# A change to a kernel

A Trainium2 kernel in Tile. Each change is traced through the code before it is run; then its result is given, and at the end why.

## The inputs

From the reference program:

~~~python
kernel_name = 'mk_recurrent_d4_jaxref_r8_752bb3'
~~~

The reference program's inputs, by name, type and shape:

~~~text
L0_attn_query: float32 [4, 1024, 128]
L0_attn_in_proj_w: float32 [384, 128]
L0_attn_out_proj_w: float32 [128, 128]
L0_ffn_W_r: float32 [128, 128]
L0_ffn_W_k: float32 [128, 128]
L0_ffn_W_v: float32 [128, 128]
L0_ffn_mu_r: float32 [128]
L0_ffn_mu_k: float32 [128]
L1_attn_Wq: float32 [128, 128]
L1_attn_bq: float32 [128]
L1_attn_Wk: float32 [128, 128]
L1_attn_bk: float32 [128]
L1_attn_Wv: float32 [128, 128]
L1_attn_bv: float32 [128]
L1_attn_Wo: float32 [128, 128]
L1_attn_bo: float32 [128]
L1_ffn_Wg: float32 [128, 8]
L1_ffn_bg: float32 [8]
L1_ffn_W1: float32 [8, 128, 256]
L1_ffn_b1: float32 [8, 256]
L1_ffn_W2: float32 [8, 256, 128]
L1_ffn_b2: float32 [8, 128]
L2_attn_Wq: float32 [128, 128]
L2_attn_bq: float32 [128]
L2_attn_Wk: float32 [128, 128]
L2_attn_bk: float32 [128]
L2_attn_Wv: float32 [128, 128]
L2_attn_bv: float32 [128]
L2_attn_Wo: float32 [128, 128]
L2_attn_bo: float32 [128]
L2_attn_W1: float32 [128, 512]
L2_attn_b1: float32 [512]
L2_attn_W2: float32 [512, 128]
L2_attn_b2: float32 [128]
L2_attn_g1: float32 [128]
L2_attn_beta1: float32 [128]
L2_attn_g2: float32 [128]
L2_attn_beta2: float32 [128]
L2_ffn_gate_w: float32 [128, 8]
L2_ffn_gate_b: float32 [8]
L2_ffn_w1: float32 [8, 128, 512]
L2_ffn_b1: float32 [8, 512]
L2_ffn_w2: float32 [8, 512, 128]
L2_ffn_b2: float32 [8, 128]
L3_attn_ln_w: float32 [128]
L3_attn_ln_b: float32 [128]
L3_attn_in_proj_w: float32 [644, 128]
L3_attn_conv_w: float32 [384, 4]
L3_attn_conv_b: float32 [384]
L3_attn_dt_bias: float32 [4]
L3_attn_A_log: float32 [4]
L3_attn_Dvec: float32 [4]
L3_attn_rms_w: float32 [256]
L3_attn_out_proj_w: float32 [128, 256]
L3_ffn_wqkv: float32 [2, 128, 1536]
L3_ffn_q_scale: float32 [2, 64]
L3_ffn_k_scale: float32 [2, 64]
L3_ffn_wo: float32 [2, 512, 128]
L3_ffn_ln_g: float32 [2, 128]
L3_ffn_ln_b: float32 [2, 128]
L3_ffn_w1: float32 [2, 128, 682]
L3_ffn_b1: float32 [2, 682]
L3_ffn_w2: float32 [2, 341, 128]
L3_ffn_b2: float32 [2, 128]
~~~

## The kernel

This version passes the check below. Parts that the changes do not touch are left out, as marked.

~~~python
import math
from contextlib import ExitStack
import numpy as np
import concourse.bass as bass
import concourse.tile as tile
from concourse import mybir
from concourse._compat import with_exitstack
from concourse.masks import make_identity
F32 = mybir.dt.float32
BF16 = mybir.dt.bfloat16
AF = mybir.ActivationFunctionType
ALU = mybir.AluOpType
AX = mybir.AxisListType
PSUM = bass.MemoryType.PSUM
P = 128
B, T, C = 4, 1024, 128
NT = T // P
NTILE = B * NT
H, HD = 16, 8
CONTEXT = 250
E8 = 8
CAP = 80
# ... lines 23 to 25 left out
HID = 341
WINDOW = 64
class Ctx:
    pass
def _layernorm(k, src, dst):
    _layernorm_parts(k, src, dst)()
def _layernorm_parts(k, src, dst):
    nc, n = k.nc, src.shape[1]
    st = k.small.tile([P, n, 6], F32, tag="ln_st", name="ln_st")
    mv = k.small.tile([P, n, 2], F32, tag="ln_mv", name="ln_mv")
    for i in range(n):
        nc.vector.bn_stats(out=st[:, i, :], in_=src[:, i, :])
        nc.vector.bn_aggr(out=mv[:, i, :], in_=st[:, i, :])
    ve = k.small.tile([P, n], F32, tag="ln_ve", name="ln_ve")
    nc.vector.tensor_scalar_add(ve, mv[:, :, 1], EPS)
    rs = k.small.tile([P, n], F32, tag="ln_rs", name="ln_rs")
    nc.gpsimd.tensor_tensor(rs, ve, k.neghalf[:, :n], ALU.pow)
    def apply():
        for i in range(n):
            nc.vector.tensor_scalar(
                dst[:, i, :], src[:, i, :], mv[:, i, 0:1], rs[:, i : i + 1], ALU.subtract, ALU.mult
            )
    return apply
def _mm(k, *args, **kw):
    k.tc.keep_in_program_order(k.nc.tensor.matmul(*args, **kw))
def _tr(k, *args):
    k.tc.keep_in_program_order(k.nc.tensor.transpose(*args))
def _ps1(k, name, shape=(P, 512), dtype=F32):
    return k.ps.tile(list(shape), dtype, tag="s", name=name, bufs=3)
def _ps2(k, name):
    return k.ps.tile([P, 2, 512], F32, tag="m", name=name, bufs=2)
def _to_fm(k, src, dst, scale=None, bias=None):
    nc, n = k.nc, src.shape[1]
    ps = _ps1(k, "tr_ps", (P, 4, P))
    for i in range(n):
        _tr(k, ps[:, i, :], src[:, i, :], k.ident)
    flat = ps[:, :n, :].rearrange("p a b -> p (a b)")
    if scale is None:
        nc.scalar.copy(dst, flat)
    else:
        nc.vector.tensor_scalar(dst, flat, scale, bias, ALU.mult, ALU.add)
def _norm_steps(k, src, dst):
    held = {}
# ... lines 69 to 75 stand in the diff
    return [a0, a1, b0, b1]
def _fm_steps(k, src, xT, b, scale=None, bias=None):
    return [
# ... lines 79 to 92 stand in the diff
            step()
def _split(nc, eng, src, dst, tmp):
    eng.tensor_copy(dst[:, 0], src)
    eng.tensor_tensor(tmp, src, dst[:, 0], ALU.subtract)
    eng.tensor_copy(dst[:, 1], tmp)
    eng.tensor_tensor(dst[:, 2], tmp, dst[:, 1], ALU.subtract)
def _interleave(*streams):
    total = max(len(s) for s in streams)
    done = [0] * len(streams)
    for step in range(total):
        for i, s in enumerate(streams):
# ... lines 104 to 107 left out
def _attention(k, pool, mode, xT, w, out, rope=None):
    nc = k.nc
    scale = HD**-0.5
    dense = {}
# ... lines 112 to 120 left out
    def project(b):
        xb = xT[:, b, 1 : T + 1]
        steps = []
        va = dense["va", b] = with_sums[b % 2]
        def half(what, hf):
            cols = slice(512 * hf, 512 * hf + 512)
            def step():
                if hf == 0:
                    dense[what] = pool.tile([P, T], F32, tag="d", name=f"{what}d", bufs=2 if mode == "window" else 1)
# ... lines 130 to 179 left out
    def load(n):
        b, g = order[n]
        q9 = pool.tile([P, 4, T], BF16, tag="q9", name="q9", bufs=3)
        k9 = with_ones[n % 3]
        heads = slice(4 * g, 4 * g + 4)
        for r in range(3):
            rows = slice(24 * r, 24 * r + 24)
            nc.sync.dma_start(q9[rows], dense["q", b][:, heads, :])
            of = dense["k", b][8 * r : 8 * r + 8, heads, :].unsqueeze(0).to_broadcast([3, 8, 4, T])
            for s in range(3):
                nc.sync.dma_start(k9[24 * r + 8 * s : 24 * r + 8 * s + 8], of[s])
        units[n] = (q9, k9)
    def maxima(n):
        held = {}
        def tile_of(parts):
            def step():
# ... lines 196 to 236 left out
                of = flat[:, 0 : m * stride].rearrange("p (n c) -> p n c", n=m)[:, :, 0:width]
                nc.vector.tensor_reduce(neg[:, j0 : j0 + m, qt0], of, AX.X, ALU.max, negate=True)
            return step
        steps = []
# ... lines 241 to 251 left out
        def spread():
# ... lines 253 to 255 left out
            rows = pool.tile([12 * NT, P], BF16, tag="negr", name="negr", bufs=2)
# ... lines 257 to 263 left out
    for hf in range(2):
        for kt in range(NT):
            c0 = max(512 * hf, 0 if mode == "full" else kt * P)
            c1 = min(512 * hf + 512, (kt + 3) * P if mode == "window" else T)
            if c0 < c1:
                blocks[hf].append((kt, c0, c1 - c0))
    def keep(pt, step, base):
        nc.gpsimd.affine_select(
# ... lines 272 to 274 left out
            compare_op=ALU.is_ge,
            fill=0.0,
            base=base,
            channel_multiplier=-step,
        )
# ... lines 280 to 286 stand in the diff
            off = kt * P - c0
            def pair(p2):
                held[hf, n, p2] = pt = pool.tile([P, 2, 512], F32, tag="pt", name="pt", bufs=5)
                for j in (2 * p2, 2 * p2 + 1):
                    sc = ps1("sc")
                    matmul(
                        sc[:, :width],
                        lhsT=k9[0:75, j, kt * P : kt * P + P],
                        rhs=q9[0:75, j, c0 : c0 + width],
# ... lines 296 to 305 left out
        def values(hf, n):
            kt, c0, width = blocks[hf][n]
# ... lines 308 to 310 left out
            for j in range(4):
                v0 = (HD + 1) * (4 * g + j)
                matmul(
                    o[32 * j : 32 * j + 32, c0 - 512 * hf : c0 - 512 * hf + width],
                    lhsT=va[:, kt, v0 : v0 + 32],
# ... lines 316 to 318 left out
                    skip_group_check=True,
                )
            if n == len(blocks[hf]) - 1:
                os = pool.tile([P, 512], F32, tag="os", name="os", bufs=2)
                nc.vector.tensor_copy(os, held.pop(("o", hf)))
# ... lines 324 to 329 stand in the diff
            rec = pool.tile([P, 4, 4, 1], F32, tag="rec", name="rec", bufs=2)
            nc.vector.reciprocal(rec, ot[:, :, :, HD : HD + 1])
            nc.vector.tensor_tensor(
                at[:, 4 * hf : 4 * hf + 4, 4 * g : 4 * g + 4, :],
                ot[:, :, :, 0:HD],
                rec.to_broadcast([P, 4, 4, HD]),
# ... lines 336 to 338 left out
        steps = []
        pair = {}
        for i, hn in enumerate(blks):
            def first(hn=hn):
                pair[hn] = weights(*hn)
                pair[hn](0)
            def second(hn=hn, i=i):
                if i >= lag:
                    values(*blks[i - lag])
                pair.pop(hn)(1)
                if i > lag and blks[i - lag - 1][0] < blks[i - lag][0]:
                    normalize(0)
            steps += [first, second]
        return steps, [lambda i=i: values(*blks[i]) for i in range(-lag, 0)] + [lambda: normalize(1)]
    def finish(b):
        at = dense.pop(("at", b))
        def step(i):
            aT = pool.tile([P, 512], F32, tag="os", name="aT", bufs=2)
            ps = ps1("at_ps")
            for c in range(4):
                transpose(ps[:, c * P : c * P + P], at[:, 4 * i + c].rearrange("p h d -> p (h d)"), k.ident)
            nc.vector.tensor_copy(aT, ps)
            return aT
        def close(i, aT):
            wo = ps1("wo_ps")
# ... lines 364 to 366 left out
            of = wo.rearrange("p (a c) -> p a c", a=4)
            if "bo" in w:
                nc.vector.tensor_tensor(to, of, w["bo"].unsqueeze(1).to_broadcast([P, 4, P]), ALU.add)
            else:
                nc.vector.tensor_copy(to, of)
        held = {}
        return [
            lambda: held.update({0: step(0)}),
            lambda: held.update({1: step(1)}),
            lambda: close(0, held[0]),
            lambda: close(1, held[1]),
        ]
    order = [(b, g) for b in range(B) for g in range(4)]
    N = len(order)
    steps, ending = maxima(0)
    begin = project(0) + [lambda: load(0), lambda: load(1)] + steps + ending
# ... lines 383 to 395 stand in the diff
                last = ending[1]
                if n + 2 < N:
                    load(n + 2)
                    steps, ending = maxima(n + 2)
                    ahead += steps[: lead - 2] + [last] + steps[lead - 2 : lead]
                else:
                    ahead.append(last)
            weights, closing = attend(n)
            streams = [ahead, weights]
            if b + 1 < B and g < 3:
                if g == 0:
                    coming = project(b + 1)
                streams.append((coming[:3], coming[3:7], coming[7:])[g])
            if late:
                for i in range(lag + 1):
# ... lines 411 to 420 stand in the diff
            late = closing + (finish(b) if g == 3 else [])
        _run(late)
        return post(B - 1)
    return begin, rest
def _first_max(k, pool, lg, name):
    nc, n = k.nc, lg.shape[1]
    full = [P, n, E8]
    m = pool.tile([P, n, 1], F32, tag="fm_m", name="fm_m")
    nc.vector.tensor_reduce(m, lg, AX.X, ALU.max)
    eq = pool.tile(full, F32, tag="fm_eq", name="fm_eq")
    nc.vector.tensor_tensor(eq, lg, m.to_broadcast(full), ALU.is_equal)
    iota = k.iota8m.unsqueeze(1).to_broadcast(full)
    nc.vector.tensor_tensor(eq, eq, iota, ALU.mult)
    i = pool.tile([P, n, 1], F32, tag="fm_i", name="fm_i")
    nc.vector.tensor_reduce(i, eq, AX.X, ALU.min)
    oh = pool.tile(full, F32, tag=name, name=name)
    nc.vector.tensor_tensor(oh, i.to_broadcast(full), iota, ALU.is_equal)
    return oh, m
def _softmax8(k, pool, lg, m, scale):
    nc, n = k.nc, lg.shape[1]
    full = [P, n, E8]
    p = pool.tile(full, F32, tag="sm_p", name="sm_p")
    nc.vector.tensor_tensor(p, lg, m.to_broadcast(full), ALU.subtract)
    nc.scalar.activation(p, p, AF.Exp, scale=scale)
    z = pool.tile([P, n, 1], F32, tag="sm_z", name="sm_z")
    nc.vector.tensor_reduce(z, p, AX.X, ALU.add)
    nc.vector.reciprocal(z, z)
    nc.vector.tensor_tensor(p, p, z.to_broadcast(full), ALU.mult)
    return p
def _logits(k, lg, of, wg, bg):
    ps = _ps1(k, "rt_ps", (P, NT, E8))
# ... lines 452 to 454 left out
def _channel_mix(k, pool, w, mu_r, mu_k, n):
    nc, xT, g = k.nc, k.xT, k.xn
    b, o = n // 2, 512 * (n % 2)
    cur, prev = xT[:, b, o + 1 : o + 513], xT[:, b, o : o + 512]
    held = Ctx()
# ... lines 460 to 462 left out
        held.x = x = pool.tile([P, 2, 512], F32, tag="pt", name="xrk", bufs=5)
# ... lines 464 to 467 left out
        _mm(k, kp, lhsT=w["wk"], rhs=held.x[:, 1, :], start=True, stop=True)
        held.y = y = pool.tile([P, 2, 512], F32, tag="pt", name="kr", bufs=5)
# ... lines 470 to 472 left out
        held.rv = _ps2(k, "rv")
# ... lines 474 to 484 left out
def _silu_steps(k, batches):
    g = k.xn
    return [
        lambda a=slice(b * NT, b * NT + NT): k.nc.scalar.activation(g[:, a, :], g[:, a, :], AF.Silu)
        for b in batches
    ]
def _moe(k, pool, wp, t, gates, eb1, eb2, b):
    nc, xT, g = k.nc, k.xT, k.xn
    ews, hs = {}, {}
    def fetch(e):
        ews[e] = ew = wp.tile([P, 512], F32, tag="ew", name="ew", bufs=3)
        nc.sync.dma_start(ew[:, 0:256], t["e1w1"][:, e])
        nc.sync.dma_start(ew[:, 256:512].rearrange("p (h c) -> p h c", h=2), t["e1w2"][:, e])
    def begin(n):
# ... lines 499 to 505 stand in the diff
        yb = _ps1(k, "yb", (P, 4, P))
        for c in range(4):
            _mm(k, yb[:, c, :], lhsT=gt[:, c, :], rhs=eb2, start=True, stop=True)
        n0 = b * NT + 4 * n
        nc.scalar.copy(g[:, n0 : n0 + 4, :], yb)
    def hidden(e, n):
        hp = _ps2(k, "hp")
        h = hs[e, n] = pool.tile([P, 2, 512], F32, tag="pt", name="h", bufs=5)
        for hh in range(2):
            rhs = xT[:, b, 1 + 512 * n : 513 + 512 * n]
            _mm(k, hp[:, hh, :], lhsT=ews[e][:, hh * P : hh * P + P], rhs=rhs, start=True, stop=True)
        for hh in range(2):
            nc.scalar.activation(h[:, hh, :], hp[:, hh, :], AF.Gelu, bias=eb1[:, e, hh : hh + 1])
    def output(e, n):
        h, w2 = hs.pop((e, n)), ews[e][:, 256:512].rearrange("p (h c) -> p h c", h=2)
        op = _ps1(k, "op", (P, 4, P))
        for c in range(4):
            for hh in range(2):
                _mm(k, op[:, c, :], lhsT=h[:, hh, c * P : c * P + P], rhs=w2[:, hh, :], start=hh == 0, stop=hh == 1)
        for c in range(4):
            to = g[:, b * NT + 4 * n + c, :]
            nc.vector.scalar_tensor_tensor(
                to, op[:, c, :], gates[:, 4 * n + c, e : e + 1], to, ALU.mult, ALU.add
            )
    held = {}
    steps = [lambda: fetch(0), lambda: fetch(1)]
# ... lines 532 to 543 left out
def _gating(k, pool, gp, lg, b):
    nc = k.nc
    full = [P, NT, E8]
    oh, m = _first_max(k, pool, lg, "oh1")
    p = _softmax8(k, pool, lg, m, 0.2)
    rest = pool.tile(full, F32, name="rest")
    nc.vector.scalar_tensor_tensor(rest, oh, LOWEST, lg, ALU.mult, ALU.add)
    oh2, _ = _first_max(k, pool, rest, "oh2")
    nc.vector.tensor_tensor(oh, oh, oh2, ALU.add)
    gates = gp.tile(full, F32, name=f"gates{b}")
    nc.vector.tensor_tensor(gates, p, oh, ALU.mult)
    z = pool.tile([P, NT, 1], F32, name="gz")
    nc.vector.tensor_reduce(z, gates, AX.X, ALU.add)
    nc.vector.tensor_scalar_add(z, z, 1e-9)
    nc.vector.reciprocal(z, z)
    nc.vector.tensor_tensor(gates, gates, z.to_broadcast(full), ALU.mult)
    return gates
def _ffn(k, pool, w, b):
    nc, s, xT = k.nc, k.s, k.xT
    a = slice(b * NT, b * NT + NT)
# ... lines 564 to 570 stand in the diff
    def hidden(n, f2):
        hp = _ps2(k, "hp2")
        held["h", n, f2] = h = pool.tile([P, 2, 512], F32, tag="pt", name="h2", bufs=5)
        for ff in range(2):
            f = 2 * f2 + ff
            rhs = xT[:, b, 1 + 512 * n : 513 + 512 * n]
            _mm(k, hp[:, ff, :], lhsT=w["f1"][:, f * P : f * P + P], rhs=rhs, start=True, stop=True)
            nc.scalar.activation(h[:, ff, :], hp[:, ff, :], AF.Relu, bias=w["fb1"][:, f : f + 1])
    def output(n, f2):
        h = held.pop(("h", n, f2))
        if f2 == 0:
            held["op", n] = _ps1(k, "op2", (P, 4, P))
        op = held["op", n]
        for c in range(4):
            for ff in range(2):
                _mm(
                    k,
                    op[:, c, :],
                    lhsT=h[:, ff, c * P : c * P + P],
                    rhs=w["f2"][:, 2 * f2 + ff, :],
                    start=f2 == 0 and ff == 0 and c == 0,
                    stop=f2 == 1 and ff == 1,
                    skip_group_check=True,
                )
        if f2 == 1:
            to = s[:, b * NT + 4 * n : b * NT + 4 * n + 4, :]
            nc.vector.tensor_tensor(to, to, held.pop(("op", n)), ALU.add)
    steps = [lambda: nc.gpsimd.tensor_tensor(s[:, a, :], s[:, a, :], k.xn[:, a, :], ALU.add), None]
    for i in range(2):
        steps += [lambda i=i: norm(i), None, lambda i=i: held.pop(("n", i))(), lambda i=i: to_fm(i)]
    bias = w["fb2"].unsqueeze(1).to_broadcast([P, NT, P])
    steps.append(lambda: nc.gpsimd.tensor_tensor(s[:, a, :], s[:, a, :], bias, ALU.add))
    for n in range(2):
# ... lines 604 to 613 stand in the diff
        with pool_of("w1") as wp:
            early = ctx.enter_context(ExitStack())
            wp0 = early.enter_context(pool_of("w0", "right"))
            w0 = wp0.tile([P, 9 * P + 2], F32, name="w0")
            nc.sync.dma_start(w0, t["w0"])
            names = ("q", "qs", "k", "ks", "v", "o", "wr", "wk", "wv")
            w = {n: w0[:, i * P : i * P + P] for i, n in enumerate(names)}
            mu_r, mu_k = w0[:, 9 * P : 9 * P + 1], w0[:, 9 * P + 1 : 9 * P + 2]
            w1 = wp.tile([P, 4 * P + 10], F32, name="w1")
            nc.sync.dma_start(w1, t["w1"])
            r1 = wp.tile([P, 2 * P + E8], F32, name="r1")
            nc.sync.dma_start(r1, t["r1"].to_broadcast([P, 2 * P + E8]))
            gates = {}
            def to_block1(b, gp, pool):
                g = xn[:, tiles_of(b), :]
                lg = {}
                def logits():
                    lg[0] = pool.tile([P, NT, E8], F32, name="lg", bufs=2)
                    of = lambda i: xT[:, b, 1 + i * P : 1 + i * P + P]
# ... lines 633 to 653 stand in the diff
                other = []
                for b in range(B):
                    other += (normed[b + 1] if b + 1 < B else []) + mix[2 * b] + mix[2 * b + 1]
                _interleave(other + _silu_steps(k, range(B)), begin)
                last = rest(lambda b: to_block1(b, wp, wp))
            early.close()
            with pool_of("w2", "right") as wp2:
                NW = 14 * P
                w2 = wp2.tile([P, NW + 20], F32, name="w2")
                nc.sync.dma_start(w2, t["w2"])
# ... lines 664 to 673 stand in the diff
    wb = {n: w2[:, i * P : i * P + P] for i, n in enumerate(("q", "qs", "k", "ks", "v", "o"))}
    for i, n in enumerate(("bq", "bqs", "bk", "bks", "g1", "be1", "g2", "be2")):
        wb[n] = w2[:, NW + i : NW + i + 1]
    wb.update(bv=r2[:, 0:P], bo=r2[:, P : 2 * P], fb2=r2[:, 2 * P : 3 * P])
    wb.update(f1=w2[:, 6 * P : 10 * P], f2=w2[:, 10 * P : 14 * P].rearrange("p (f d) -> p f d", d=P))
    wb.update(fb1=w2[:, NW + 8 : NW + 12])
    gate_w, gate_b = w2[:, NW + 12 : NW + 20], r2[:, 3 * P : 3 * P + E8]
    wa = {n: w1[:, i * P : i * P + P] for i, n in enumerate("qkvo")}
    wa.update(bq=w1[:, 4 * P : 4 * P + 1], bk=w1[:, 4 * P + 1 : 4 * P + 2])
    wa.update(bv=r1[:, 0:P], bo=r1[:, P : 2 * P])
    eb1 = wp.tile([P, E8, 2], F32, name="eb1")
    nc.sync.dma_start(eb1, t["e1b1"])
    eb2 = wp.tile([E8, P], F32, name="eb2")
    nc.sync.dma_start(eb2, t["e1b2"])
    def to_block2(b, pool):
        held = {}
        def logits():
# ... lines 691 to 706 stand in the diff
        return steps
    moe = lambda pool, b: _moe(k, pool, wp, t, gates[b], eb1, eb2, b) + _silu_steps(k, [b])
    with pool_of("a1") as pool:
        begin, rest = _attention(k, pool, "causal", xT, wa, s)
        _interleave(moe(pool, 0) + moe(pool, 1) + moe(pool, 2), last, begin)
        last = rest(lambda b: to_block2(b, pool) if b < B - 1 else [])
    with pool_of("a2") as pool:
        rope = pool.tile([P, 2, T], F32, name="rope")
# ... lines 715 to 838 stand in the diff
    NH, HP, NS = 4, 64, 64
    ZX, HT = 644, 512
    pin = k.tc.keep_in_program_order
    ps1 = lambda shape, name: k.ps.tile(shape, F32, tag="u", name=name, bufs=8)
    def matmul(*args, **kw):
        pin(nc.tensor.matmul(*args, **kw))
# ... lines 845 to 847 left out
    r3 = wp.tile([P, 12], F32, name="r3")
    nc.sync.dma_start(r3, t["r3"].to_broadcast([P, 12]))
# ... lines 850 to 863 left out
    def half_steps(h):
        v = Ctx()
        hf, n0 = h % 2, 4 * h
        def norm():
            v.xn = pool.tile([P, 4, C], F32, name="ln_x3", bufs=1)
# ... lines 869 to 951 left out
        def weigh():
            nc.vector.tensor_tensor(v.wdt, v.wdt, v.dt, ALU.mult)
        v.cb = {}
        v.norm, v.to_fm, v.project, v.conv, v.raw_dt = norm, to_fm, project, conv, raw_dt
        v.softplus, v.sums, v.gates, v.weigh = softplus, sums, gates, weigh
# ... lines 957 to 962 left out
        first, last = n % NT == 0, n % NT == NT - 1
# ... lines 964 to 1023 left out
        def turn():
            yf = u.y.rearrange("p h d -> p (h d)")
            yt_ps = ps1([P, 2, P], "yt_ps")
            for gq in range(2):
                transpose(yt_ps[:, gq, :], yf[:, gq * P : gq * P + P], k.ident)
            u.yt = pool.tile([P, 2, P], F32, name="yt", bufs=1)
            nc.scalar.copy(u.yt, yt_ps)
            sq = pool.tile([P, 256], F32, name="sq3", bufs=1)
            u.ss = pool.tile([P, 1], F32, name="ss3", bufs=2)
            nc.scalar.activation(sq, yf, AF.Square, accum_out=u.ss)
# ... lines 1034 to 1042 left out
        u.exponents, u.weights, u.products = exponents, weights, products
        u.turn, u.norm, u.out = turn, norm, out
        return u
    slots = {}
    def put(at, *steps):
        slots.setdefault(at, []).extend(steps)
    before = None
    for h in range(2 * B):
        v = half_steps(h)
        at = 3 + 25 * h
# ... lines 1053 to 1055 left out
        put(at, v.raw_dt, lambda v=v: v.project(2))
# ... lines 1057 to 1088 left out
    for name, base in (("shift", -1), ("carry", P - 1)):
# ... lines 1090 to 1101 left out
def _local_layers(k, pool, w4, wqkv, r4, xpos, xx, fetch, finish):
    nc = k.nc
    NH, D = 8, 64
# ... lines 1105 to 1107 left out
    def matmul(*args, **kw):
        pin(nc.tensor.matmul(*args, **kw))
# ... lines 1110 to 1150 left out
        vb, va = vbs[g % 5], vas[g % 5]
# ... lines 1152 to 1252 left out
        def turn():
            t.pT = pool.tile([P, NH, P], F32, name="pT", bufs=1)
            for i in range(2):
                pp = ps1([P, 4, P], "pt_ps")
                for h in range(4):
                    transpose(pp[:, h, :], t.pr[:, 4 * i + h, :], k.ident)
                (nc.scalar.copy if i else nc.vector.tensor_copy)(t.pT[:, 4 * i : 4 * i + 4, :], pp)
# ... lines 1260 to 1283 left out
        t.values, t.to_fm, t.scores, t.weights = values, to_fm, scores, weights
        t.turn, t.mix, t.turn_out, t.out = turn, mix, turn_out, out
    ends = [pool.tile([P, 512], F32, name=f"he{i}") for i in range(2)]
# ... lines 1287 to 1292 left out
        held = Ctx()
# ... lines 1294 to 1321 left out
        def gates():
            held.hh = [pool.tile([P, 512], F32, name="hh", bufs=3) for m in range(2)] + [ends[i]]
            for m in range(3):
                ag, rows = part(m, 1)
                nc.scalar.activation(held.hh[m][:rows], ag, AF.Gelu, bias=w.b1g[:rows, m : m + 1])
        def hidden():
            for m in range(3):
                ag, rows = part(m, 0)
                hh = held.hh[m][:rows]
                nc.vector.scalar_tensor_tensor(hh, ag, w.b1a[:rows, m : m + 1], hh, ALU.add, ALU.mult)
# ... lines 1332 to 1355 left out
    steps = []
# ... lines 1357 to 1365 left out
    aside = []
    def close(n):
        steps = glu(n // (2 * B), n // 2 % B, n % 2)
# ... lines 1369 to 1372 left out
    for i in range(len(tiles) + 2):
# ... lines 1374 to 1377 left out
        share = -(-len(aside) // (4 - (i - 2) % 4))
        now, aside = aside[:share], aside[share:]
        def beside():
            if now:
                step = now.pop(0)
                if step:
                    steps.append(step)
# ... lines 1385 to 1390 left out
        if 0 <= i + 2 - (B - 1) * NT < NT:
            steps.append(lambda st=(i + 2) % NT: tabs.update({(1, st): table(1, st)}))
        if i + 4 < NT:
            steps.append(lambda st=i + 4: tabs.update({(0, st): table(0, st)}))
        at(i, "weights")
        at(i + 1, "to_fm")
        beside()
        at(i - 1, "mix")
        at(i + 2, "norms")
        at(i - 2, "out")
        beside()
        at(i + 2, "values")
# ... lines 1403 to 1414 stand in the diff
    nc.sync.dma_start(k.w3, t["w3"])
    k.wqkv0 = wp.tile([P, 1536], F32, name="wqkv0")
    nc.sync.dma_start(k.wqkv0, t["w4"][:, 0, 0:1536])
def _block3(k, t, out):
    nc = k.nc
    s, xn = k.s, k.xn
    outv = out.rearrange("b (n p) c -> p (b n) c", p=P)
    with k.tc.tile_pool(name="w4", bufs=1) as wp, k.tc.tile_pool(name="l3", bufs=1) as pool, k.tc.tile_pool(
        name="ps3", bufs=1, space=PSUM
    ) as k.ps:
        NW = 512 + 2 * HID + 384 + 8
        r4 = wp.tile([P, 2, 256], F32, name="r4")
        nc.sync.dma_start(r4.rearrange("p l c -> p (l c)"), t["r4"].to_broadcast([P, 512]))
        w4 = wp.tile([P, 2, NW], F32, name="w4")
# ... lines 1429 to 1437 stand in the diff
                nc.scalar.activation(xn[:, a, :], xn[:, a, :], AF.Silu)
                k.dump(3, n, s[:, a, :], xn[:, a, :])
                nc.gpsimd.tensor_tensor(xn[:, a, :], s[:, a, :], xn[:, a, :], ALU.mult)
            else:
                x = ends.pop(n)
                nc.vector.tensor_tensor(x, x, xn[:, a, :], ALU.add)
                nc.sync.dma_start(outv[:, a, :], x)
        slots = _mamba(k, t, wp, pool)
        local, begin, last = _local_layers(k, pool, w4, (k.wqkv0, wqkv1), r4, t["xpos"], xn, fetch, finish)
# ... lines 1447 to 1453 left out
        slots = [lambda slot=slot: run(slot) for slot in slots]
        _interleave(local[:begin], slots[:9])
        _interleave(local[begin:], slots[9:])
        run(last)
@with_exitstack
def tile_blocks(ctx: ExitStack, tc: tile.TileContext, t, out, dump=None):
    nc = tc.nc
    k = Ctx()
    k.nc, k.tc = nc, tc
    k.dump = dump or (lambda *a: None)
    const = ctx.enter_context(tc.tile_pool(name="const", bufs=1))
    k.small = ctx.enter_context(tc.tile_pool(name="small", bufs=2))
    k.xn = const.tile([P, NTILE, C], F32, name="xn")
# ... lines 1467 to 1477 stand in the diff
    make_identity(nc, k.ident)
    k.ones = const.tile([P, P], F32, name="ones")
    nc.gpsimd.memset(k.ones, 1.0)
    k.neghalf = const.tile([P, 16], F32, name="neghalf")
    nc.gpsimd.memset(k.neghalf, -0.5)
    k.iota8m = const.tile([P, E8], F32, name="iota8m")
    nc.gpsimd.iota(k.iota8m, [[1, E8]], base=-E8, channel_multiplier=0, allow_small_or_imprecise_dtypes=True)
    k.tri = const.tile([P, P], F32, name="tri")
    nc.gpsimd.affine_select(
        out=k.tri,
        in_=k.ones,
# ... lines 1489 to 1491 left out
        base=0,
        channel_multiplier=-1,
# ... lines 1494 to 1497 left out
    for name, width, reach in (("causal", P, None), ("window", 3 * P, CONTEXT)):
        m = k.mask[name] = const.tile([P, width], BF16, name=f"mask_{name}")
        nc.gpsimd.memset(m, 0.0)
        base = width - P
        for st, ba in [(-1, base)] + ([(1, reach - 1 - base)] if reach is not None else []):
            nc.gpsimd.affine_select(
                out=m,
                in_=m,
                pattern=[[st, width]],
                compare_op=ALU.is_ge,
                fill=NEG,
# ... lines 1509 to 1516 stand in the diff
        _block3(k, t, out)
_BY_PLACE = np.arange(P).reshape(H, HD).T.reshape(P)
def _rope_tables():
    f32 = np.float32
    i = np.arange(HD // 2, dtype=f32)
    f0 = np.exp(i * f32(-np.log(10000.0) * 2.0 / HD))
    f2 = f32(1.0) / f32(10000.0) ** (np.arange(0, HD, 2, dtype=f32) / f32(HD))
    out = np.zeros((P, 2, 2, T), f32)
    pos = np.arange(T, dtype=f32)
    d = np.arange(P) % HD
# ... lines 1527 to 1532 left out
def _xpos_tables():
# ... lines 1534 to 1537 left out
    pos = np.arange(T, dtype=f32)
    fr = pos[:, None] * inv[None, :]
    base = (half + f32(0.4 * hd)) / f32(1.4 * hd)
    scale = base[None, :] ** ((pos - T // 2) / f32(WINDOW // 2))[:, None]
# ... lines 1542 to 1547 left out
def _layout(v):
# ... lines 1549 to 1553 left out
    col = lambda a: a.reshape(-1, P).T
# ... lines 1555 to 1625 left out
~~~

## The check

Each version is built for the chip and then run in the instruction-level simulator with its race detector on. The run must end, and the outputs must be finite and agree with the reference within bounds. A version can fail by a data race, a semaphore race, a deadlock, NaN or inf, wrong values, a read of memory that it has not written, or a refusal by the build. The simulator fills memory that was never written with NaN and refuses most reads of bytes that still belong to an earlier tile. Tile gives a tile its slot at its first write; tiles of one tag take their slots in the order in which the code first writes them, while other ready work may be reordered; a deadlock over slots is found when the kernel is built.

## Change 1, to the kernel above

~~~diff
--- before.py
+++ after.py
@@ -69,7 +69,7 @@
     def part(i):
         a = slice(4 * i, 4 * i + 4)
         return [
-            lambda: held.update({i: _layernorm_parts(k, src[:, a, :], dst[:, a, :])}),
+            lambda: held.update({i: _layernorm_parts(k, src()[:, a, :], dst[:, a, :])}),
             lambda: held.pop(i)(),
         ]
     (a0, b0), (a1, b1) = part(0), part(1)
@@ -79,14 +79,22 @@
         lambda i=i: _to_fm(k, src[:, 4 * i : 4 * i + 4, :], xT[:, b, 1 + 512 * i : 513 + 512 * i], scale, bias)
         for i in range(2)
     ]
-def _update_steps(k, b):
+def _x_tile(k, of):
+    x = k.xpool.tile([P, NT, C], F32, tag="x", name="x", bufs=2)
+    k.nc.sync.dma_start(x, of)
+    return x
+def _update_steps(k, b, of):
+    nc = k.nc
     a = slice(b * NT, b * NT + NT)
-    s, g, x = k.s[:, a, :], k.xn[:, a, :], k.x[:, a, :]
-    return [
-        lambda: k.nc.gpsimd.tensor_tensor(g, s, g, ALU.mult),
-        None,
-        lambda: k.nc.vector.tensor_tensor(x, x, g, ALU.add),
-    ]
+    s, g = k.s[:, a, :], k.xn[:, a, :]
+    held = {}
+    def fetch():
+        held["x"] = _x_tile(k, of)
+    def add():
+        nc.vector.tensor_tensor(held["x"], held["x"], g, ALU.add)
+        nc.sync.dma_start(k.parked[b], held["x"])
+    steps = [fetch, lambda: nc.gpsimd.tensor_tensor(g, s, g, ALU.mult), None, add]
+    return steps + _norm_steps(k, lambda: held["x"], g)
 def _run(steps):
     for step in steps:
         if step:
@@ -280,7 +288,7 @@
     def attend(n):
         b, g = order[n]
         q9, k9 = units.pop(n)
-        va, at = dense["va", b], dense["at", b]
+        va = dense["va", b]
         held = {}
         def weights(hf, n):
             kt, c0, width = blocks[hf][n]
@@ -324,6 +332,9 @@
                 held["os", hf] = os
         def normalize(hf):
             os = held.pop(("os", hf))
+            if ("at", b) not in dense:
+                dense["at", b] = pool.tile([P, NT, H, HD], F32, tag="at", name="at", bufs=1)
+            at = dense["at", b]
             ot = _ps1(k, "ot", (P, 4, 4, 32))
             for c in range(4):
                 transpose(ot[:, c].rearrange("p j d -> p (j d)"), os[:, c * P : c * P + P], k.ident)
@@ -383,13 +394,11 @@
     steps, ending = maxima(1)
     lead = 2 * len(steps) // 5
     begin += steps[:lead]
-    def rest(post, aside=[]):
+    def rest(post, beside=lambda b: []):
         nonlocal steps, ending
         late = []
-        aside = list(aside)
+        aside = []
         for n, (b, g) in enumerate(order):
-            if g == 0:
-                dense["at", b] = pool.tile([P, NT, H, HD], F32, tag="at", name="at", bufs=2)
             ahead = []
             if n + 1 < N:
                 ahead = steps[lead:] + ending[:1]
@@ -411,10 +420,12 @@
                     weights.insert(1 + 2 * i, late[i])
                 for i, step in enumerate(late[lag + 1 :]):
                     weights.insert(min(len(weights), 2 * lag + 4 + 3 * i), step)
+            if g == 0:
+                aside += beside(b)
             if b and g == 1:
                 aside += post(b - 1)
             share = -(-len(aside) // (4 - g))
-            if share and (b == 0 or g):
+            if share:
                 streams.append(aside[:share])
                 aside = aside[share:]
             _interleave(*streams)
@@ -499,7 +510,7 @@
         gt_ps = _ps1(k, "gt_ps", (E8, 4, P))
         for c in range(4):
             _tr(k, gt_ps[:, c, :], gates[:, 4 * n + c, :], k.ident)
-        gt = wp.tile([E8, 4, P], F32, name="gt", bufs=1)
+        gt = pool.tile([P, 512], F32, tag="side", name="gt", bufs=2)[0:E8].rearrange("p (a b) -> p a b", a=4)
         nc.vector.tensor_copy(gt, gt_ps)
         return gt
     def biases(n, gt):
@@ -564,7 +575,9 @@
     held = {}
     def norm(i):
         c = slice(b * NT + 4 * i, b * NT + 4 * i + 4)
-        held["x", i] = xn = pool.tile([P, 4, C], F32, tag="os", name="ln_x", bufs=2)
+        held["x", i] = xn = pool.tile([P, 512], F32, tag="side", name="ln_x", bufs=2).rearrange(
+            "p (n c) -> p n c", c=C
+        )
         held["n", i] = _layernorm_parts(k, s[:, c, :], xn)
     def to_fm(i):
         _to_fm(k, held.pop(("x", i)), xT[:, b, 1 + 512 * i : 513 + 512 * i], w["g2"], w["be2"])
@@ -604,10 +617,11 @@
         steps += [lambda n=n: hidden(n, 0), lambda n=n: hidden(n, 1)]
         steps += [lambda n=n: output(n, 0), lambda n=n: output(n, 1)]
     return steps
-def _blocks012(k, t, after):
+def _blocks012(k, t):
     nc = k.nc
-    x, xT, s, xn = k.x, k.xT, k.s, k.xn
+    xT, s, xn = k.xT, k.s, k.xn
     tiles_of = lambda b: slice(b * NT, b * NT + NT)
+    xin = [t["x"][b].rearrange("(n p) c -> p n c", p=P) for b in range(B)]
     with ExitStack() as ctx:
         pool_of = lambda name, side="left": k.tc.tile_pool(name=name, bufs=1, side=side)
         k.ps = ctx.enter_context(k.tc.tile_pool(name="ps", bufs=2, space=PSUM))
@@ -633,21 +647,19 @@
                     _logits(k, lg[0], of, w1[:, 4 * P + 2 : 4 * P + 10], r1[:, 2 * P : 2 * P + E8])
                 def gate():
                     gates[b] = _gating(k, pool, gp, lg[0], b)
-                return (
-                    _update_steps(k, b)
-                    + _norm_steps(k, x[:, tiles_of(b), :], g)
-                    + _fm_steps(k, g, xT, b)
-                    + [logits, None, gate]
-                )
+                return _update_steps(k, b, xin[b]) + _fm_steps(k, g, xT, b) + [logits, None, gate]
             with pool_of("a0") as pool:
                 rope = pool.tile([P, 2, T], F32, name="rope")
                 nc.sync.dma_start(rope, t["rope"][:, 0])
                 wa = {n: w[n] for n in names[:6]}
+                held = {}
                 normed = [
-                    _norm_steps(k, x[:, tiles_of(b), :], xn[:, tiles_of(b), :])
+                    [lambda b=b: held.update({b: _x_tile(k, xin[b])})]
+                    + _norm_steps(k, lambda b=b: held[b], xn[:, tiles_of(b), :])
                     + _fm_steps(k, xn[:, tiles_of(b), :], xT, b)
                     for b in range(B)
                 ]
+                normed[0].insert(1, normed[1].pop(0))
                 begin, rest = _attention(k, pool, "window", xT, wa, s, rope)
                 _run(normed[0])
                 mix = [_channel_mix(k, pool, w, mu_r, mu_k, n) for n in range(2 * B)]
@@ -664,10 +676,10 @@
                 r2 = wp2.tile([P, 3 * P + E8], F32, name="r2")
                 nc.sync.dma_start(r2, t["r2"].to_broadcast([P, 3 * P + E8]))
                 lg2 = wp2.tile([P, NTILE, E8], F32, name="lg2")
-                _blocks12(k, t, after, wp, pool_of, gates, last, (w1, r1, w2, r2, lg2))
-def _blocks12(k, t, after, wp, pool_of, gates, last, weights):
+                _blocks12(k, t, wp, pool_of, gates, last, (w1, r1, w2, r2, lg2))
+def _blocks12(k, t, wp, pool_of, gates, last, weights):
     nc = k.nc
-    x, xT, s, xn = k.x, k.xT, k.s, k.xn
+    xT, s, xn = k.xT, k.s, k.xn
     tiles_of = lambda b: slice(b * NT, b * NT + NT)
     w1, r1, w2, r2, lg2 = weights
     NW = 14 * P
@@ -691,16 +703,18 @@
             fm = held.pop("fm")
             _logits(k, lg2[:, tiles_of(b), :], lambda i: fm[i // 4][:, i % 4 * P : i % 4 * P + P], gate_w, gate_b)
         def plain(i):
-            held.setdefault("fm", []).append(pool.tile([P, 512], F32, tag="os", name="fm", bufs=2))
+            held.setdefault("fm", []).append(pool.tile([P, 512], F32, tag="side", name="fm", bufs=2))
             n0 = b * NT + 4 * i
             _to_fm(k, xn[:, n0 : n0 + 4, :], held["fm"][i])
         def norm(i):
             n0 = b * NT + 4 * i
-            held["x", i] = pool.tile([P, 4, C], F32, tag="os", name="ln_x", bufs=2)
+            held["x", i] = pool.tile([P, 512], F32, tag="side", name="ln_x", bufs=2).rearrange(
+                "p (n c) -> p n c", c=C
+            )
             held["n", i] = _layernorm_parts(k, xn[:, n0 : n0 + 4, :], held["x", i])
         def to_fm(i):
             _to_fm(k, held.pop(("x", i)), xT[:, b, 1 + 512 * i : 513 + 512 * i], wb["g1"], wb["be1"])
-        steps = _update_steps(k, b) + _norm_steps(k, x[:, tiles_of(b), :], xn[:, tiles_of(b), :])
+        steps = _update_steps(k, b, k.parked[b])
         steps += [lambda: plain(0), lambda: plain(1), None, logits]
         for i in range(2):
             steps += [lambda i=i: norm(i), None, lambda i=i: held.pop(("n", i))(), lambda i=i: to_fm(i)]
@@ -715,124 +729,126 @@
         nc.sync.dma_start(rope, t["rope"][:, 1])
         begin, rest = _attention(k, pool, "full", xT, wb, s, rope)
         _interleave(moe(pool, B - 1), begin)
-        _run(rest(lambda b: _ffn(k, pool, wb, b), to_block2(B - 1, pool)))
-    with pool_of("e2") as ep, pool_of("m2") as pool:
-        eb1 = ep.tile([P, E8, 4], F32, name="mb1")
-        nc.sync.dma_start(eb1, t["e2b1"])
-        eb2 = ep.tile([P, E8, P], F32, name="mb2")
-        nc.sync.dma_start(eb2.rearrange("p e d -> p (e d)"), t["e2b2"].to_broadcast([P, E8 * P]))
-        ew1 = ep.tile([P, E8, 512], F32, name="mw1")
-        nc.sync.dma_start(ew1, t["e2w1"])
-        ew2 = ep.tile([P, E8, 4, P], F32, name="mw2")
-        nc.sync.dma_start(ew2, t["e2w2"])
-        slot = ep.tile([P, NTILE], F32, name="slot")
-        prob = ep.tile([P, NTILE], F32, name="prob")
-        with k.tc.tile_pool(name="n2", bufs=1) as np_:
-            _route(k, np_, lg2, slot, prob)
-        _experts(k, pool, t, ew1, eb1, ew2, eb2, slot, prob, after)
-def _route(k, pool, lg, slot, prob):
-    nc = k.nc
-    oh, m = _first_max(k, pool, lg, "oh")
-    p = _softmax8(k, pool, lg, m, 1.0)
+        route, experts, gates = _switch(k, pool, wp, t, lg2)
+        def beside(b):
+            if b == 0:
+                return to_block2(B - 1, pool) + route
+            return experts if b == 1 else gates(b - 2) + _end_steps(k, b - 2)
+        def post(b):
+            return _ffn(k, pool, wb, b) + (gates(b) + _end_steps(k, b) if b >= B - 2 else [])
+        _run(rest(post, beside))
+def _switch(k, pool, wp, t, lg):
+    nc, xn = k.nc, k.xn
+    NS = CAP * E8
     full = [P, NTILE, E8]
-    nc.vector.tensor_tensor(p, p, oh, ALU.mult)
-    nc.vector.tensor_reduce(prob, p, AX.X, ALU.add)
-    ohf = oh.rearrange("p n e -> p (n e)")
-    tot = _ps1(k, "tot_ps", full)
-    nc.tensor.matmul(tot.rearrange("p n e -> p (n e)"), lhsT=k.ones, rhs=ohf, start=True, stop=True)
-    tots = pool.tile(full, F32, name="tots")
-    nc.vector.tensor_copy(tots, tot)
-    before = pool.tile([P, E8, NTILE], F32, name="before")
-    for e in range(E8):
-        nc.vector.tensor_tensor_scan(
-            before[:, e, :], k.ones[:, :NTILE], tots[:, :, e], 0.0, ALU.mult, ALU.add
+    rows = pool.tile([P, NTILE], mybir.dt.uint32, name="rows")
+    prob = pool.tile([P, NTILE], F32, name="prob")
+    sent = k.tc.dram_tile([NS + P, C], F32, name="sent")
+    back = k.tc.dram_tile([NS + P, C], F32, name="back")
+    zero = pool.tile([P, NS], F32, tag="slots", name="zero")[:, 0:C]
+    nc.gpsimd.memset(zero, 0.0)
+    for i in range(NS // P):
+        nc.sync.dma_start(sent[i * P : i * P + P, :], zero)
+    nc.sync.dma_start(back[NS : NS + P, :], zero)
+    own = pool.tile([P, 2], F32, name="own")
+    for i, base in enumerate((1, NS)):
+        nc.gpsimd.iota(
+            own[:, i : i + 1], [[0, 1]], base=base, channel_multiplier=1, allow_small_or_imprecise_dtypes=True
         )
-    cum = _ps1(k, "cum_ps", full)
-    nc.tensor.matmul(cum.rearrange("p n e -> p (n e)"), lhsT=k.tri, rhs=ohf, start=True, stop=True)
-    pos = pool.tile(full, F32, name="pos")
-    nc.vector.tensor_tensor(pos, cum, before.rearrange("p e n -> p n e"), ALU.add)
-    nc.vector.tensor_tensor(pos, pos, tots, ALU.subtract)
-    nc.vector.tensor_tensor(pos, pos, oh, ALU.mult)
-    place = pool.tile([P, NTILE], F32, name="place")
-    nc.vector.tensor_reduce(place, pos, AX.X, ALU.add)
-    base = pool.tile([P, NTILE], F32, name="base")
-    nc.vector.tensor_tensor(pos, oh, k.iota8m.unsqueeze(1).to_broadcast(full), ALU.mult)
-    nc.vector.tensor_reduce(base, pos, AX.X, ALU.add)
-    nc.vector.tensor_scalar(base, base, float(CAP), float(CAP * E8), ALU.mult, ALU.add)
-    nc.vector.tensor_tensor(base, base, place, ALU.add)
-    nc.vector.tensor_scalar(place, place, float(CAP), None, ALU.is_le)
-    nc.vector.tensor_tensor(base, base, place, ALU.mult)
-    nc.vector.tensor_scalar_add(slot, base, -1.0)
-def _experts(k, pool, t, ew1, eb1, ew2, eb2, slot, prob, after):
-    nc = k.nc
-    x, s, xn = k.x, k.s, k.xn
-    NS = CAP * E8
-    iota = pool.tile([P, NS], F32, name="iota640", bufs=1)
-    nc.gpsimd.iota(iota, [[1, NS]], base=0, channel_multiplier=0, allow_small_or_imprecise_dtypes=True)
-    mine = pool.tile([P, E8], F32, name="mine", bufs=1)
-    nc.gpsimd.iota(mine, [[CAP, E8]], base=0, channel_multiplier=1, allow_small_or_imprecise_dtypes=True)
-    dp = _ps2(k, "disp_ps")
-    for n in range(NTILE):
-        oh = pool.tile([P, NS], F32, name="slot_oh", bufs=3)
-        nc.vector.tensor_scalar(oh, iota, slot[:, n : n + 1], None, ALU.is_equal)
-        for i, (c0, c1) in enumerate(((0, 512), (512, NS))):
-            nc.tensor.matmul(
-                dp[:, i, : c1 - c0], lhsT=xn[:, n, :], rhs=oh[:, c0:c1], start=n == 0, stop=n == NTILE - 1
+    eb1 = pool.tile([P, E8, 4], F32, name="mb1")
+    nc.sync.dma_start(eb1, t["e2b1"])
+    held = {}
+    def choose():
+        held["oh"], held["m"] = _first_max(k, pool, lg, "oh")
+    def likely():
+        oh = held["oh"]
+        p = _softmax8(k, pool, lg, held["m"], 1.0)
+        nc.vector.tensor_tensor(p, p, oh, ALU.mult)
+        nc.vector.tensor_reduce(prob, p, AX.X, ALU.add)
+    def count():
+        ohf = held["oh"].rearrange("p n e -> p (n e)")
+        for name, m in (("tot", k.ones), ("cum", k.tri)):
+            ps = held[name] = _ps1(k, name + "_ps", full)
+            _mm(k, ps.rearrange("p n e -> p (n e)"), lhsT=m, rhs=ohf, start=True, stop=True)
+        tots = held["tots"] = pool.tile(full, F32, tag="fm_eq", name="tots")
+        nc.vector.tensor_copy(tots, held["tot"])
+        pos = held["pos"] = pool.tile(full, F32, tag="sm_p", name="pos")
+        nc.vector.tensor_tensor(pos, held["cum"], tots, ALU.subtract)
+    def queue():
+        tots, before = held["tots"], pool.tile([P, NS], F32, tag="slots", name="before")
+        before = before[:, 0 : E8 * NTILE].rearrange("p (e n) -> p e n", e=E8)
+        for e in range(E8):
+            nc.vector.tensor_tensor_scan(
+                before[:, e, :], k.ones[:, :NTILE], tots[:, :, e], 0.0, ALU.mult, ALU.add
             )
-    disp = pool.tile([P, NS], F32, name="disp", bufs=1)
-    nc.vector.tensor_copy(disp[:, 0:512], dp[:, 0, :])
-    nc.scalar.copy(disp[:, 512:NS], dp[:, 1, : NS - 512])
-    eo = pool.tile([CAP, E8, P], F32, name="eo", bufs=1)
-    for e in range(E8):
+        pos = held["pos"]
+        nc.vector.tensor_tensor(pos, pos, before.rearrange("p e n -> p n e"), ALU.add)
+    def place():
+        oh, pos = held["oh"], held["pos"]
+        place = pool.tile([P, NTILE], F32, name="place")
+        base = pool.tile([P, NTILE], F32, name="base")
+        nc.vector.tensor_tensor(pos, pos, oh, ALU.mult)
+        nc.vector.tensor_reduce(place, pos, AX.X, ALU.add)
+        nc.vector.tensor_tensor(pos, oh, k.iota8m.unsqueeze(1).to_broadcast(full), ALU.mult)
+        nc.vector.tensor_reduce(base, pos, AX.X, ALU.add)
+        nc.vector.scalar_tensor_tensor(base, base, float(CAP), place, ALU.mult, ALU.add)
+        nc.vector.tensor_scalar(base, base, own[:, 0:1], None, ALU.subtract)
+        nc.vector.tensor_scalar(place, place, float(CAP), None, ALU.is_le)
+        nc.vector.tensor_tensor(base, base, place, ALU.mult)
+        nc.vector.tensor_scalar(rows, base, own[:, 1:2], None, ALU.add)
+    row_of = lambda n: bass.IndirectOffsetOnAxis(ap=rows[:, n : n + 1], axis=0)
+    def send(n):
+        nc.gpsimd.indirect_dma_start(out=sent, out_offset=row_of(n), in_=xn[:, n, :], in_offset=None)
+    def fetch(e):
+        w1, w2 = (wp.tile([P, 512], F32, tag="ew", name="ew", bufs=3) for _ in range(2))
+        nc.sync.dma_start(w1, t["e2w1"][:, e])
+        nc.sync.dma_start(w2.rearrange("p (f d) -> p f d", d=P), t["e2w2"][:, e])
+        held["w", e] = w1, w2
+    def load():
+        held["rows"] = [wp.tile([P, 512], F32, tag="ew", name="slots_tm", bufs=3) for _ in range(2)]
+        for tm, a0, a1 in zip(held["rows"], (0, 4), (4, NS // P)):
+            held[a0] = tm.rearrange("p (a c) -> p a c", c=C)[:, 0 : a1 - a0]
+            nc.sync.dma_start(held[a0], sent[a0 * P : a1 * P, :].rearrange("(a p) c -> p a c", p=P))
+    def turn():
+        held["fm"] = pool.tile([P, NS], F32, tag="slots", name="slots_fm")
+        for a0, a1 in ((0, 4), (4, NS // P)):
+            _to_fm(k, held[a0], held["fm"][:, a0 * P : a1 * P])
+    def hidden(e):
         hp = _ps1(k, "eh_ps", (P, 4, CAP))
-        h = pool.tile([P, 4, CAP], F32, name="eh", bufs=2)
+        held["h", e] = h = pool.tile([P, 512], F32, tag="side", name="eh", bufs=2)[:, : 4 * CAP].rearrange(
+            "p (f c) -> p f c", f=4
+        )
+        w1, of = held["w", e][0], held["fm"][:, e * CAP : e * CAP + CAP]
         for f in range(4):
-            nc.tensor.matmul(
-                hp[:, f, :],
-                lhsT=ew1[:, e, f * P : f * P + P],
-                rhs=disp[:, e * CAP : e * CAP + CAP],
-                start=True,
-                stop=True,
-            )
+            _mm(k, hp[:, f, :], lhsT=w1[:, f * P : f * P + P], rhs=of, start=True, stop=True)
         for f in range(4):
             nc.scalar.activation(h[:, f, :], hp[:, f, :], AF.Gelu_apprx_tanh, bias=eb1[:, e, f : f + 1])
-        op = _ps1(k, "eo_ps", (CAP, P))
+    def output(e):
+        op, h, w2 = _ps1(k, "eo_ps", (CAP, P)), held.pop(("h", e)), held.pop(("w", e))[1]
         for f in range(4):
-            nc.tensor.matmul(op, lhsT=h[:, f, :], rhs=ew2[:, e, f, :], start=f == 0, stop=f == 3)
-        nc.vector.tensor_tensor(eo[:, e, :], op, eb2[0:CAP, e, :], ALU.add)
-    for n in range(8):
-        sb = _ps1(k, "slot_ps", (P, 4, P))
-        for c in range(4):
-            col = slot[:, 4 * n + c : 4 * n + c + 1]
-            nc.tensor.matmul(sb[:, c, :], lhsT=col.to_broadcast([P, P]), rhs=k.ident, start=True, stop=True)
-        ohT = pool.tile([CAP, E8, 512], F32, name="ohT", bufs=2)
-        for e in range(E8):
-            nc.vector.tensor_scalar(
-                ohT[:, e, :],
-                sb[0:CAP].rearrange("p a b -> p (a b)"),
-                mine[0:CAP, e : e + 1],
-                None,
-                ALU.is_equal,
+            _mm(k, op, lhsT=h[:, f, :], rhs=w2[:, f * P : f * P + P], start=f == 0, stop=f == 3)
+        eb2 = pool.tile([CAP, C], F32, name="mb2", bufs=2)
+        nc.sync.dma_start(eb2, t["e2b2"][:, e * P : e * P + P].to_broadcast([CAP, P]))
+        eo = pool.tile([CAP, C], F32, name="eo", bufs=2)
+        nc.vector.tensor_tensor(eo, op, eb2, ALU.add)
+        nc.sync.dma_start(back[e * CAP : e * CAP + CAP, :], eo)
+    def gates(b):
+        a = slice(b * NT, b * NT + NT)
+        def fetch(n):
+            nc.gpsimd.indirect_dma_start(out=xn[:, n, :], out_offset=None, in_=back, in_offset=row_of(n))
+        def weigh():
+            nc.gpsimd.tensor_tensor(
+                xn[:, a, :], xn[:, a, :], prob[:, a].unsqueeze(2).to_broadcast([P, NT, C]), ALU.mult
             )
-        gp = _ps1(k, "comb_ps", (P, 4, P))
-        for c in range(4):
-            for e in range(E8):
-                nc.tensor.matmul(
-                    gp[:, c, :],
-                    lhsT=ohT[:, e, c * P : c * P + P],
-                    rhs=eo[:, e, :],
-                    start=e == 0,
-                    stop=e == E8 - 1,
-                )
-        g = pool.tile([P, 4, P], F32, name="g2", bufs=3)
-        for c in range(4):
-            nc.scalar.activation(g[:, c, :], gp[:, c, :], AF.Silu, scale=prob[:, 4 * n + c : 4 * n + c + 1])
-        a = slice(4 * n, 4 * n + 4)
-        k.dump(2, n, s[:, a, :], g)
-        nc.gpsimd.tensor_tensor(g, s[:, a, :], g, ALU.mult)
-        nc.vector.tensor_tensor(x[:, a, :], x[:, a, :], g, ALU.add)
-        if n % 2 == 1:
-            after(n // 2)
+        return [lambda n=n: fetch(n) for n in range(b * NT, b * NT + NT)] + [None, weigh] + _silu_steps(k, [b])
+    experts = [lambda n=n: send(n) for n in range(NTILE)]
+    experts += [load, None, turn, lambda: fetch(0)]
+    for e in range(E8):
+        experts.append(lambda e=e: hidden(e))
+        if e + 1 < E8:
+            experts.append(lambda e=e: fetch(e + 1))
+        experts.append(lambda e=e: output(e))
+    return [choose, likely, count, queue, place], experts, gates
 def _mamba(k, t, wp, pool):
     nc = k.nc
     s = k.s
@@ -1403,12 +1419,10 @@
         while now:
             beside()
     return steps, begin, [step for step in aside + close(4 * B - 1) if step]
-def _norm3(k, b):
+def _end_steps(k, b):
     nc = k.nc
     a = slice(b * NT, b * NT + NT)
-    _layernorm(k, k.x[:, a, :], k.xn[:, a, :])
-    nc.gpsimd.tensor_copy(k.s[:, a, :], k.xn[:, a, :])
-    nc.sync.dma_start(k.parked[:, a, :], k.x[:, a, :])
+    return _update_steps(k, b, k.parked[b]) + [lambda: nc.gpsimd.tensor_copy(k.s[:, a, :], k.xn[:, a, :])]
 def _weights3(k, t, wp):
     nc = k.nc
     k.w3 = wp.tile([P, 644 + 12 + 3 + 4 + 256], F32, name="w3")
@@ -1429,9 +1443,8 @@
         wqkv1 = wp.tile([P, 1536], F32, name="wqkv1")
         ends = {}
         def fetch(n):
-            a = slice(4 * n, 4 * n + 4)
             ends[n] = pool.tile([P, 4, C], F32, name="x_end", bufs=1)
-            nc.sync.dma_start(ends[n], k.parked[:, a, :])
+            nc.sync.dma_start(ends[n], k.parked[n // 2][:, 4 * (n % 2) : 4 * (n % 2) + 4, :])
         def finish(n, part):
             a = slice(4 * n, 4 * n + 4)
             if part == 0:
@@ -1467,11 +1480,7 @@
     k.s = const.tile([P, NTILE, C], F32, name="s")
     stream = ctx.enter_context(ExitStack())
     upto3 = stream.enter_context(tc.tile_pool(name="upto3", bufs=1))
-    k.x = upto3.tile([P, NTILE, C], F32, name="x")
-    xin = t["x"].rearrange("b (n p) c -> p (b n) c", p=P)
-    for b in range(B):
-        a = slice(b * NT, b * NT + NT)
-        nc.sync.dma_start(k.x[:, a, :], xin[:, a, :])
+    k.xpool = upto3
     k.xT = upto3.tile([P, B, T + 1], F32, name="xT")
     nc.gpsimd.memset(k.xT[:, :, 0:1], 0.0)
     k.ident = const.tile([P, P], F32, name="ident")
@@ -1509,8 +1518,8 @@
                 base=ba,
                 channel_multiplier=-st,
             )
-    k.parked = tc.dram_tile([P, NTILE, C], F32, name="x_parked")
-    _blocks012(k, t, lambda b: _norm3(k, b))
+    k.parked = [tc.dram_tile([P, NT, C], F32, name=f"x{b}") for b in range(B)]
+    _blocks012(k, t)
     stream.close()
     with tc.tile_pool(name="early3", bufs=1, side="right") as wp:
         _weights3(k, t, wp)
~~~

### Trace

1. The diff, in order.
- `_norm_steps` takes `src()` instead of an array.
- `_x_tile` and `_update_steps` replace the resident `k.x` with tag "x" (`bufs=2`, 4 KiB per partition each) and the DRAM tiles `k.parked[b]`.
- `attend` no longer captures `at`. `normalize` looks up `dense["at", b]` and allocates it when absent, with tag "at" going from `bufs=2` to 1.
- `rest` takes `beside`, and `share` now also runs at g == 0.
- `gt`, `ln_x` and `fm` move to tag "side".
- `_blocks012` fetches x for each batch.
- `_route` and `_experts` become `_switch`, with DRAM tiles `sent` and `back`, uint32 `rows`, and indirect DMAs.
- `_norm3` becomes `_end_steps`, and block 3 reads `k.parked[n // 2]`.

2. x tiles. `normed[0].insert(1, normed[1].pop(0))` places two fetches first, x0 and x1. The first write of x2 waits for the readers of x0, which are the statistics and `apply` in `normed[0]`, run before it by `_run(normed[0])`. Batch 3 follows batch 1 in the same way. In `_update_steps`, `fetch` writes the tile, `add` updates it and stores it, and `_norm_steps` then reads it through `held["x"]`. The name is bound before the lambda runs. The park store only reads the tile, as the normalisation does, so two readers raise no question.

3. Parked rows. Block 0 writes `parked[b]` and block 1 reads it through `to_block2`. That call rewrites it, and `_end_steps` reads it again. Block 3 reads `k.parked[n // 2][:, 4 * (n % 2) : ...]`. For n=0 this is batch 0, tiles 0 to 3; for n=5, batch 2, tiles 4 to 7; for n=7, batch 3, tiles 4 to 7. These match the old flat indices.

4. Slot arithmetic. For expert e and one-based queue place q, `base` is (e-8)*80+q. Subtracting `own[:,0]` = 1+p and adding `own[:,1]` = 640+p gives 80e+q-1. With e=0, q=1 the row is 0; with e=7, q=80 it is 639. A dropped token is multiplied to zero and gets 640+p, at most 767, inside the 768 rows. Within one indirect DMA the kept rows differ, and the dropped rows differ by p. The Trainium skill's DMA page requires unique scatter indices, and they are.

5. Who writes `sent` and `back`. `sent` rows 0 to 639 are zeroed by five stores of 128 rows. `load` reads rows 0 to 511 and 512 to 639. `back` rows 640 to 767 come from `zero`, and rows 80e to 80e+79 come from `eo` for eight experts. Every row that a gather can name has a writer.

6. Order of the switch against `xn`. `experts` joins at b=1, g=0, and `share` at g=3 divides by 1, so everything drains before b=2. `gates(0)` overwrites `xn` of batch 0 at b=2, after `send(0..7)` and after `_ffn(0)`, posted at b=1. For batches 2 and 3, `post` puts `_ffn` before `gates`. Block 2's last logits run at b=0 ahead of `route`. The order holds.

7. Tags in the routing. `zero`, `before` and `slots_fm` share the single "slots" tile in turn. `zero` is last read by its stores, and `before` is last read in `queue`. `tots` takes "fm_eq" after `_first_max` is done with it, and `pos` takes "sm_p" after `prob` is reduced. `tot` and `cum` each need 1 KiB of a bank, two of the three "s" buffers. The subtraction takes one PSUM input (`cum`) and one SBUF input (`tots`). Legal.

8. Lifetime of `at`. The old `attend` ran `va, at = dense["va", b], dense["at", b]` when called, so `normalize` kept the tile however late it ran. The new one runs `if ("at", b) not in dense:` when `normalize` itself runs. Can the key be gone by then? At the end of each trip stands `late = closing + (finish(b) if g == 3 else [])`. `finish(b)` is a call, and its first line, outside any step, is `at = dense.pop(("at", b))`.

9. Trips by hand for b=0.
- g=0: `normalize(0)` runs within `weights` and creates tile A. `closing` is held in `late`; its `normalize(1)` runs during g=1 and finds A in `dense`.
- g=1 and g=2: the same, and `normalize(1)` of g=2 runs during g=3 with the key still present.
- g=3: `normalize(0)` writes A for tiles 0 to 3. After `_interleave`, `finish(0)` pops A while `closing` of g=3 has not run.
- n=4 (b=1, g=0): `late` is inserted into `weights`. `normalize(1)` of (0, 3) finds no ("at", 0), allocates a new tile A', and writes `at[:, 4:8, 12:16, :]` into A'.

10. What `finish(0)` reads. Its closure holds A. `step(1)` transposes `at[:, 4 + c].rearrange("p h d -> p (h d)")`, all 16 heads, for tiles 4 to 7. Heads 12 to 15 of those tiles, columns 96 to 127, were to be written only by the call that went to A'. Nothing writes them in A. The four transposes read 32 unwritten columns in each of four tiles, on every schedule that runs.

11. Could the build stop first? A' needs the one "at" slot while A still has readers later in the code, the transposes of `finish`. Those are pinned on TensorE only among TensorE work, and they do not depend on the VectorE write into A'. The waiting write keeps `ot`, one of three "s" buffers, so two remain for `at_ps` and the scores. Other ready work may pass the waiting write. The printed lines thus show no closed cycle, although `maxima`, partly left out, also uses PSUM tiles, so a slot deadlock stays possible.

12. How the bytes look. For b=0 in pool "a0" this is the first tile of tag "at", with no earlier "at" tile behind it. The missing columns are never-written memory. If the run did not stop at the read, the NaN fill would go through `aT` and `wo` into `s`. For b=1 the slot holds bytes of A', an earlier tile.

13. Weighing. The routing arithmetic, DRAM rows and x tiles hold. The certain fault is the early pop in `finish`, which sends the last quarter-group's second half to another tile. The forecast is a failure at the `finish` transposes, which read part of `at` that was never written. A slot deadlock is the next candidate, and NaN reported as such comes after it.

Verdict before the run: it reads memory that it has not written, or goes out of bounds (chance of passing: 4 in 100).

### Result

The version produced NaN or inf.

~~~text
NonfiniteError: at_ps_2523 has 16384 nan elements, 25%
~~~

## Trying a fix

Steps 8 to 10 found it. `at_ps` holds 128 by 512 = 65536 elements; 16384 NaN, 25%, are the 32 unwritten head columns, transposed in four tiles. `finish` must leave the key in `dense` for the later `normalize(1)`; a plain lookup supplies that and keeps the lazy allocation.

~~~diff
--- before.py
+++ after.py
@@ -363,5 +363,5 @@
         return steps, [lambda i=i: values(*blks[i]) for i in range(-lag, 0)] + [lambda: normalize(1)]
     def finish(b):
-        at = dense.pop(("at", b))
+        at = dense["at", b]
         def step(i):
             aT = pool.tile([P, 512], F32, tag="os", name="aT", bufs=2)
~~~

The held-back `normalize(1)` now finds the tile that `finish` reads, and runs before both transposing steps. The next batch has its own key and first writes its tile in `normalize(0)`, placed after those steps, so one slot should suffice; no extra tile is made. The main risk is a second fault hidden behind the early NaN, in the indirect DMAs or the routing, which have not yet run. Chance of passing: 82 in 100.

The patched version passed the check.

The run confirms that one "at" tile now serves `normalize` and `finish` without NaN or deadlock (not run on a chip). The patch cures the fault and keeps the whole change; it gives up only the removal of the key from `dense`. That the next batch's `normalize(0)` comes after both transposing steps leans on `lag` and `blks`, which stand in left-out lines, so that part was likely rather than shown. Looking the key up inside `step` would also do.

## Why change 1 failed

The deciding rule comes from the code: a lookup or a `pop` happens when its Python line runs, and `finish(b)` runs its first line while the list `late` is being built. In the kernel before the change the same pop stood there, and it was safe because `attend` had captured `at` itself. A chip would be harmed too, since by the code it would transpose bytes that no instruction wrote for this tile (not run).

The trace in hindsight. The trace reached the real cause and placed the failure rightly at the `finish` transposes, but it forecast a stop at the read of unwritten memory. The read was let through, and the check reported NaN in the transposes' output. Steps 8 to 10 decided the case.

Step 13 ranked the symptoms wrongly: "NaN reported as such comes after it". The true report was NaN, from the fill that step 12 named; the message names `at_ps`, not `aT` or `s`. The slot deadlock left open in step 11, which rested partly on left-out lines of `maxima`, is settled for the failing version: the build finished and the run began. The patched version passed, so the routing, the indirect DMAs and the parked rows show no fault in this check.

To carry over. When a change moves the allocation of a shared tile into a deferred step guarded by `not in dense`, check every `pop` of that key for whether it runs while step lists are built or when the steps run. A pop before the last deferred writer splits one tile into two.
